# A change to a kernel

A Trainium2 kernel in raw Bass. Each change is traced through the code before it is run; then its result is given, and at the end why.

## The inputs

From the reference program:

~~~python
kernel_name = 'mk_sandwich_d1_jaxref_r4_9863d5'
~~~

The reference program's inputs, by name, type and shape:

~~~text
L0_attn_hidden_states: float32 [2, 2048, 1024]
L0_attn_w_qkv: float32 [1536, 1024]
L0_attn_b_qkv: float32 [1536]
L0_attn_w_dense: float32 [1024, 1024]
L0_attn_b_dense: float32 [1024]
L0_ffn_W_base: float32 [1024, 1024]
L0_ffn_b_base: float32 [1024]
L0_ffn_W_router: float32 [8, 1024]
L0_ffn_A: float32 [8, 16, 1024]
L0_ffn_B: float32 [8, 1024, 16]
~~~

## The kernel

This version passes the check below. Parts that the changes do not touch are left out, as marked.

~~~python
from contextlib import ExitStack
import numpy as np
import concourse.bass as bass
from concourse import mybir
F32 = mybir.dt.float32
F32R = mybir.dt.float32r
BF16 = mybir.dt.bfloat16
ALU = mybir.AluOpType
ACT = mybir.ActivationFunctionType
AX = mybir.AxisListType
P = 128
BATCH, SEQ, HID = 2, 2048, 1024
HEADS, GROUPS = 32, 8
HD = HID // HEADS
QPG = HEADS // GROUPS
EXPERTS, RANK = 8, 16
ER = EXPERTS * RANK
KC = HID // P
TG = 512
NTG = BATCH * SEQ // TG
TPG = TG // P
UPB = SEQ // TG
QK_TILES = GROUPS + GROUPS * HD // P
BLOCK, LOCAL, VERT = 64, 16, 8
BPT = P // BLOCK
LT = LOCAL // BPT
EPS = 1e-5
SM_SCALE = 1.0 / HD
NEG = -1.0e30
CREDIT = 16
def max_segments(tile):
    end = (tile + 1) * P
    if tile < LT:
        start, pieces = 0, []
        while end - start > 0:
            width = (end - start) % 512 or 512
            pieces.append((start, width))
            start += width
        return pieces
    start = (tile - LT) * P + BLOCK
    return [(start, BLOCK)] + [(start + BLOCK + i * 512, 512) for i in range(2)]
def has_vertical(tile):
    return tile > (VERT - 1) // BPT + LT
def edge_is_vertical(tile):
    return (BPT * (tile - LT) + 2) % VERT == 0
def steps_of(unit):
    first = unit * TPG
    last = first + TPG - 1
    steps = []
    for key in range(0, last + 1):
        lo = max(key, first)
        full = min(key + LT - 1, last)
        start = (lo - first) * P
        mid = max(full - first + 1, 0) * P if full >= lo else start
        end = mid
        if first <= key + LT <= last:
            end = mid + (P if edge_is_vertical(key + LT) else BLOCK)
        if (BPT * key + 2) % VERT == 0 and has_vertical(last) and key + LT < last:
            end = TG
        if end > start:
            steps.append((key, start, mid, end))
# ... lines 62 to 67 stand in the diff
        ps = lambda name: ctx.enter_context(nc.psum_tensor(name, [P, 512], F32))
        sem = lambda name: ctx.enter_context(nc.semaphore(name))
        wqk = sb("wqk", [P, KC, QK_TILES * P])
        wv = sb("wv", [P, KC, GROUPS * HD])
        bqk = sb("bqk", [P, QK_TILES])
        bv = sb("bv", [P, GROUPS * HD])
        idn = sb("idn_p", [P, P])
        xin = sb("xin", [P, TPG, HID])
        stats = sb("stats_p", [P, TPG, 2, 6])
        mean_var = sb("mean_var_p", [P, TPG, 2])
        var_eps = sb("var_eps_p", [P, TPG])
        minus_half = sb("minus_half_p", [P, TPG])
        rstd = sb("rstd_p", [P, TPG])
        xn = [sb(f"xn{i}", [P, HID]) for i in range(2)]
        x_t = [sb(f"x_t{i}", [P, KC, TG]) for i in range(2)]
        cos_sin = [sb(f"cos_sin{i}", [P, 2, TG]) for i in range(2)]
        raw = [sb(f"raw{i}", [P, TG]) for i in range(2)]
        swapped = [sb(f"swapped{i}", [P, TG]) for i in range(2)]
        with_cos = [sb(f"with_cos{i}", [P, TG]) for i in range(2)]
        with_sin = [sb(f"with_sin{i}", [P, TG]) for i in range(2)]
        turned = [sb(f"turned{i}", [P, TG]) for i in range(2)]
        hi = [sb(f"hi{i}", [P, TG], F32R) for i in range(2)]
        lo = [sb(f"lo{i}", [P, TG], F32R) for i in range(2)]
        v_sb = [sb(f"v_sb{i}", [P, GROUPS * HD]) for i in range(2)]
        ps_t = [ps(f"ps_t{i}") for i in range(2)]
        ps_qk = [ps(f"ps_qk{i}") for i in range(4)]
        ps_v = [ps(f"ps_v{i}") for i in range(2)]
        passed = sem("passed_p")
        weights_in = sem("weights_in")
        consts_in = sem("consts_in")
        wv_in = sem("wv_in")
        x_in = [sem(f"x_in{t}") for t in range(TPG)]
        rope_in = [sem(f"rope_in{i}") for i in range(2)]
        stats_done = sem("stats_done")
        aggr_done = sem("aggr_done")
        eps_done = sem("eps_done")
        rstd_done = sem("rstd_done")
        xn_done = sem("xn_done")
        tr_done = sem("tr_done")
        xt_done = sem("xt_done")
        qk_done = sem("qk_done")
        raw_done = sem("raw_done")
        swap_done = sem("swap_done")
        cos_done = sem("cos_done")
        sin_done = sem("sin_done")
        turned_done = sem("turned_done")
        hi_done = sem("hi_done")
        lo_done = sem("lo_done")
        vps_done = sem("vps_done")
        v_done = sem("v_done")
        qk_stored = [sem(f"qk_stored{i}") for i in range(2)]
        v_stored = [sem(f"v_stored{i}") for i in range(2)]
        def x_tile(n, t):
# ... lines 121 to 134 left out
        def _(sp):
# ... lines 136 to 138 left out
            sp.dma_start(idn[:], ident).then_inc(consts_in, 16)
# ... lines 140 to 150 left out
            def body(n, j, last):
                if not last:
                    sp.dma_start(cos_sin[1 - j][:], rope[bass.ds(n + 1, 1)].rearrange("o p a s -> (o p) a s")
                                 ).then_inc(rope_in[1 - j], 16)
                for r in range(QK_TILES):
# ... lines 156 to 164 left out
                    if r in MOVE_AT and not last and not (isinstance(n, int) and n + 2 > LAST):
                        t = MOVE_AT.index(r)
# ... lines 167 to 177 left out
        def _(pool):
# ... lines 179 to 186 left out
            def body(n, j, last):
                pool.wait_ge(rope_in[j], table_loads(n, j))
                if not last:
# ... lines 190 to 198 left out
        def _(act):
            act.sem_inc(raw_done, CREDIT)
            act.sem_inc(xt_done, CREDIT)
            def move(n, t, buf):
                for half in range(2):
                    act.wait_ge(tr_done, (n * TPG + t) * 2 + half + 1)
                    act.activation(x_t[buf][:, half * 4:half * 4 + 4, t * P:(t + 1) * P],
                                   ps_t[half][:].rearrange("p (k s) -> p k s", k=4),
                                   ACT.Copy).then_inc(xt_done, 1)
# ... lines 208 to 210 left out
            def body(n, j, last):
                def split_hi(r):
# ... lines 213 to 215 left out
                    act.activation(hi[r % 2][:], turned[r % 2][:], ACT.Copy,
                                   scale=SM_SCALE if r < GROUPS else 1.0).then_inc(hi_done, 1)
                for r in range(QK_TILES + 2):
# ... lines 219 to 226 left out
                    if r in MOVE_AT and not last:
                        move(n + 1, MOVE_AT.index(r), 1 - j)
            loop_groups(act, body)
        @block.vector
        def _(dve):
# ... lines 232 to 235 left out
            def group_stats(n):
                for t in range(TPG):
                    dve.wait_ge(x_in[t], (n + 1) * 16)
                    for half in range(2):
                        last = dve.bn_stats(stats[:, t, half, :], xin[:, t, half * 512:(half + 1) * 512])
                    last.then_inc(stats_done, 1)
                for t in range(TPG):
                    dve.wait_ge(stats_done, n * TPG + t + 1)
                    dve.sem_inc(passed, 1)
                    last = dve.bn_aggr(mean_var[:, t, :], stats[:, t].rearrange("p a b -> p (a b)"))
                last.then_inc(aggr_done, 1)
# ... lines 247 to 259 left out
            def body(n, j, last):
                dve.wait_ge(rope_in[j], table_loads(n, j))
                if not last:
                    group_stats(n + 1)
                for r in range(QK_TILES + 3):
# ... lines 265 to 274 left out
                    if r >= 3:
                        q = r - 3
                        dve.wait_ge(hi_done, n * QK_TILES + q + 1)
                        dve.scalar_tensor_tensor(lo[q % 2][:], turned[q % 2][:],
# ... lines 279 to 281 left out
                    if 1 <= r <= QK_TILES:
# ... lines 283 to 286 left out
                        dve.tensor_tensor(turned[(r - 1) % 2][:], with_cos[(r - 1) % 2][:],
                                          with_sin[(r - 1) % 2][:], ALU.add).then_inc(turned_done, 1)
                    if r in NORM_AT and not last:
                        normalise(n + 1, NORM_AT.index(r))
# ... lines 291 to 297 left out
        def _(pe):
            def transposes(n, t):
                pe.wait_ge(xn_done, n * TPG + t + 1)
                for half in range(2):
                    pe.wait_ge(xt_done, (n * TPG + t - 1) * 2 + half + 1 + CREDIT)
                    for c in range(4):
                        k = half * 4 + c
                        last = pe.transpose(ps_t[half][:, c * P:(c + 1) * P],
                                            xn[t % 2][:, k * P:(k + 1) * P], idn[:])
                    last.then_inc(tr_done, 1)
# ... lines 308 to 312 left out
            def body(n, j, last):
                pe.wait_ge(xt_done, (n + 1) * TPG * 2 + CREDIT)
                for r in range(QK_TILES):
# ... lines 316 to 321 left out
                    if r in MOVE_AT and not last:
                        transposes(n + 1, MOVE_AT.index(r))
# ... lines 324 to 330 left out
def attend(nc, masks, ident, q_hi, q_lo, k_hi, k_lo, v_in, o_out, sum_out, finish_weights):
    STEPS = [steps_of(u) for u in range(UPB)]
    NS = [len(s) for s in STEPS]
    CHUNKS = [[(tl, h, c) for h in range(QPG) for tl in range(TPG)
               for c in range(len(max_segments(u * TPG + tl)))] for u in range(UPB)]
    NCH = [len(c) for c in CHUNKS]
    UNITS = 2 * UPB
    step0 = [sum(NS[w % UPB] for w in range(u)) for u in range(UNITS + 1)]
    chunk0 = [sum(NCH[w % UPB] for w in range(u)) for u in range(UNITS + 1)]
    fixes = [[s for s in STEPS[u] if s[0] >= u * TPG or s[3] > s[2]] for u in range(UPB)]
    fix0 = [sum(len(fixes[w % UPB]) * QPG for w in range(u)) for u in range(UNITS + 1)]
    BODY_STEPS, BODY_CHUNKS, BODY_FIXES = step0[-1], chunk0[-1], fix0[-1]
    assert BODY_STEPS % 2 == 0 and all(n % 2 == 0 for n in NCH)
    BODIES = BATCH * GROUPS // 2
    with ExitStack() as ctx:
        sb = lambda name, shape, dt=F32: ctx.enter_context(nc.sbuf_tensor(name, shape, dt))
        ps = lambda name: ctx.enter_context(nc.psum_tensor(name, [P, 512], F32))
        sem = lambda name: ctx.enter_context(nc.semaphore(name))
        kp = [sb(f"kp{i}", [P, SEQ], F32R) for i in range(2)]
        qp = [sb(f"qp{i}", [P, QPG, TG], F32R) for i in range(4)]
        v1 = [sb(f"v1_{i}", [P, SEQ // P, 2 * HD]) for i in range(2)]
        probs = [[sb(f"probs{i}_{h}", [P, TG]) for h in range(QPG)] for i in range(2)]
        part_max = sb("part_max", [P, QPG * TPG, 3])
        neg_max = [sb(f"neg_max{i}", [P, QPG * TPG]) for i in range(2)]
        max_row = [sb(f"max_row{i}", [QPG * TPG, P], F32R) for i in range(2)]
        o_sb = [sb(f"o_sb{i}", [P, 2, TG]) for i in range(2)]
        idn = sb("idn_a", [P, P])
        idn_bf = sb("idn_bf", [P, P], BF16)
        mask_f = sb("mask_f", [P, P + BLOCK])
        mask_bf = sb("mask_bf", [P, P + BLOCK], BF16)
        ps_max = [ps(f"ps_max{i}") for i in range(2)]
        ps_s = [ps(f"ps_s{h}") for h in range(QPG)]
        ps_o = [ps(f"ps_o{i}") for i in range(2)]
        passed = sem("passed_a")
        consts_in = sem("consts_in_a")
        consts_bf = sem("consts_bf")
        ones_set = sem("ones_set")
        q_in = [sem(f"q_in{i}") for i in range(4)]
        k_in = [sem(f"k_in{i}") for i in range(2)]
        v_in_s = [sem(f"v_in{i}") for i in range(2)]
        row_in = [sem(f"row_in{i}") for i in range(2)]
        chunk_done = sem("chunk_done")
        reduced = sem("reduced")
        neg_done = sem("neg_done")
        rowt_done = sem("rowt_done")
        row_done = sem("row_done")
        scores_done = sem("scores_done")
        exp_done = sem("exp_done")
        fix_done = sem("fix_done")
        pv_done = sem("pv_done")
        o_done = sem("o_done")
        o_stored = [sem(f"o_stored{i}") for i in range(2)]
        weights3_in = sem("weights3_in")
        block = ctx.enter_context(nc.Block())
        def body_groups(n):
            b = n >> 2
            if not isinstance(n, int):
                b.max_val = BATCH - 1
            return b, (n & 3) * 2
        def load_q(sp, n, u):
            b, g = body_groups(n)
            blk = (b * UPB + u % UPB) * GROUPS + g + u // UPB
            for part, src in ((0, q_hi), (1, q_hi), (2, q_lo)):
                sp.dma_start(qp[u % 4][part * HD:(part + 1) * HD].bitcast(F32),
                             src[bass.ds(blk, 1)].rearrange("o (h d) s -> (o d) h s", h=QPG).bitcast(F32)
                             ).then_inc(q_in[u % 4], 16)
        def load_kv(sp, n, j):
            b, g = body_groups(n)
            for part, src in ((0, k_hi), (1, k_lo), (2, k_hi)):
                sp.dma_start(kp[j][part * HD:(part + 1) * HD].rearrange("d (n s) -> d n s", n=UPB).bitcast(F32),
                             src.rearrange("(n g) d s -> n g d s", g=GROUPS)[bass.ds(b * UPB, UPB), bass.ds(g + j, 1)]
                             .rearrange("n o d s -> (o d) n s").bitcast(F32)
                             ).then_inc(k_in[j], 16)
# ... lines 404 to 436 stand in the diff
            body(BODIES - 1, True)
        @block.sync
        def _(sp):
            for i in range(2):
                sp.sem_inc(row_in[i], CREDIT)
                sp.sem_inc(o_stored[i], CREDIT)
            sp.dma_start(idn[:], ident).then_inc(consts_in, 16)
            sp.dma_start(mask_f[:], masks).then_inc(consts_in, 16)
            def put_row(u, n):
                sp.wait_ge(row_done, n * UNITS + u + 1 + CREDIT)
                sp.dma_start(qp[u % 4][3 * HD:3 * HD + 1].bitcast(F32), max_row[u % 2][:].bitcast(F32)
                             ).then_inc(row_in[u % 2], 16)
            def store_o(n, u):
                sp.wait_ge(o_done, (n * UNITS + u + 1) * 2 + CREDIT)
                b, g = body_groups(n)
                blk = (b * UPB + u % UPB) * GROUPS + g + u // UPB
                for hh in range(2):
                    for dst, first, size in ((o_out, 0, HD), (sum_out, HD, 1)):
                        sp.dma_start(dst[bass.ds(blk, 1)].rearrange("o (i h d) s -> h (o d) i s", i=2, h=2)[hh],
                                     o_sb[u % 2][hh * 2 * HD + first:hh * 2 * HD + first + size]
                                     ).then_inc(o_stored[u % 2], 16)
            load_kv(sp, 0, 0)
# ... lines 459 to 479 stand in the diff
            loop_bodies(sp, body)
            for i in range(2):
                sp.wait_ge(o_stored[i], CREDIT + BODIES * UNITS // 2 * 64)
        @block.gpsimd
        def _(pool):
            for j in range(2):
                pool.memset(v1[j][:, :, HD:2 * HD], 1.0).then_inc(ones_set, 1)
            def body(n, last):
                for u in range(UNITS):
                    for s, (key, start, mid, end) in enumerate(STEPS[u % UPB]):
                        step = step0[u] + s
                        if (key, start, mid, end) not in fixes[u % UPB]:
                            continue
                        for h in range(QPG):
                            pool.wait_ge(exp_done, (n * BODY_STEPS + step) * QPG + h + 1)
                            pool.sem_inc(passed, 1)
                            p = probs[step % 2][h]
                            if key >= (u % UPB) * TPG:
                                pool.affine_select(out=p[:, start:start + P], in_=p[:, start:start + P],
                                                   compare_op=ALU.is_ge, fill=0.0, base=0,
                                                   pattern=[[1, P]], channel_multiplier=-1
                                                   ).then_inc(fix_done, 1)
                            else:
                                pool.affine_select(out=p[:, mid:end], in_=p[:, mid:end],
                                                   compare_op=ALU.is_ge, fill=0.0, base=-BLOCK,
                                                   pattern=[[0, end - mid]], channel_multiplier=1
                                                   ).then_inc(fix_done, 1)
            loop_bodies(pool, body)
        @block.scalar
        def _(act):
            act.sem_inc(row_done, CREDIT)
# ... lines 511 to 543 stand in the diff
        def _(dve):
            dve.sem_inc(reduced, CREDIT)
            dve.sem_inc(neg_done, CREDIT)
            dve.wait_ge(consts_in, 32)
            dve.tensor_copy(idn_bf[:], idn[:]).then_inc(consts_bf, 1)
# ... lines 549 to 584 stand in the diff
                start, width = segs[seg]
                k = kp[(u // UPB) % 2]
                bank = ps_max[c % 2]
                if c == 0:
                    pe.wait_ge(q_in[u % 4], n * 96 + (u // 4 + 1) * 48)
                    if u % UPB == 0:
                        pe.wait_ge(k_in[(u // UPB) % 2], n * 48 + (u // UNITS + 1) * 48)
                if row_unit is not None:
                    pe.wait_ge(row_done, n * UNITS + row_unit + 1 + CREDIT)
                pe.wait_ge(reduced, n * BODY_CHUNKS + first_chunk(u) + c - 1 + CREDIT)
                diag = seg == len(segs) - 1
                edge = tile >= LT and seg == 0 and not edge_is_vertical(tile)
                lhs = qp[u % 4][0:3 * HD, h, tl * P:(tl + 1) * P]
                if seg == 0 and has_vertical(tile):
                    vert = (VERT - 1) * BLOCK
                    step = start - vert
                    rhs = k[0:3 * HD, vert:vert + 2 * step].rearrange("p (a b) -> p a b", a=2)[:, :, 0:BLOCK]
                    mm = pe.matmul(bank[:, 0:2 * BLOCK], lhs, rhs, start=True, stop=not edge)
                    at = BLOCK
                else:
                    mm = pe.matmul(bank[:, 0:width], lhs, k[0:3 * HD, start:start + width],
                                   start=True, stop=not (edge or diag))
                    at = 0
                if edge:
                    mm = pe.matmul(bank[:, at:at + BLOCK], idn_bf[:], mask_bf[:, P:P + BLOCK],
                                   start=False, stop=True)
                if diag:
# ... lines 612 to 621 stand in the diff
                j, step = (u // UPB) % 2, u // UNITS * BODY_STEPS + step0[u % UNITS] + s
                if s == 0:
                    pe.wait_ge(row_in[u % 2], (n * (UNITS // 2) + u // 2 + 1) * 16 + CREDIT)
                if step > 0:
                    pe.wait_ge(exp_done, (n * BODY_STEPS + step - 1) * QPG + h + 1)
                pe.matmul(ps_s[h][:, start:end], kp[j][0:3 * HD + 1, key * P:(key + 1) * P],
                          qp[u % 4][0:3 * HD + 1, h, start:end], start=True, stop=True
                          ).then_inc(scores_done, 1)
            def context(u, s, h, n):
                key, start, mid, end = STEPS[u % UPB][s]
                if (key, start, mid, end) in fixes[u % UPB]:
                    before = len([x for x in STEPS[u % UPB][:s] if x in fixes[u % UPB]])
                    pe.wait_ge(fix_done, n * BODY_FIXES + fix0[u] + before * QPG + h + 1)
                pe.wait_ge(exp_done, (n * BODY_STEPS + step0[u] + s) * QPG + h + 1)
                if s == 0:
                    if u % UPB == 0:
                        pe.wait_ge(v_in_s[u // UPB], n * 16 + 16)
                    pe.wait_ge(o_done, (n * UNITS + u - 1) * 2 + h // 2 + 1 + CREDIT)
                rows = slice((h % 2) * 2 * HD, (h % 2 + 1) * 2 * HD)
                mm = pe.matmul(ps_o[h // 2][rows, start:end], v1[(u // UPB) % 2][:, key, :],
# ... lines 642 to 691 stand in the diff
    with ExitStack() as ctx:
        sb = lambda name, shape, dt=F32: ctx.enter_context(nc.sbuf_tensor(name, shape, dt))
        ps = lambda name, width=512: ctx.enter_context(nc.psum_tensor(name, [P, width], F32))
        sem = lambda name: ctx.enter_context(nc.semaphore(name))
        two = lambda name, shape: [sb(f"{name}{i}", shape) for i in range(2)]
        idn = sb("idn_f", [P, P])
        bd, bb = sb("bd", [P, HID]), sb("bb", [P, HID])
        rev = sb("rev", [P, EXPERTS])
        minus_half = sb("minus_half_f", [P, 1])
        ctx_t, inv, xt = two("ctx_t", [P, KC, P]), two("inv", [P, KC, P]), two("x_res", [P, HID])
        a_sb, y_sb, x1 = two("a_sb", [P, HID]), two("y_sb", [P, HID]), two("x1_", [P, HID])
        xn2, x2_t = two("xn2_", [P, HID]), two("x2_t", [P, KC, P])
        f_sb, z_sb, out_sb = two("f_sb", [P, HID]), two("z_sb", [P, HID]), two("out_sb", [P, HID])
        stats = [two(f"stats{k}_", [P, 2, 6]) for k in range(3)]
        mean_var = [two(f"mean_var{k}_", [P, 2]) for k in range(3)]
        var_eps = [two(f"var_eps{k}_", [P, 1]) for k in range(3)]
        rstd = [two(f"rstd{k}_", [P, 1]) for k in range(3)]
        shift = [two(f"shift{k}_", [P, 1]) for k in range(3)]
        logits, top, first, second = (two(f"{k}_", [P, EXPERTS]) for k in ("logits", "top", "first", "second"))
        score, best = two("score", [P, EXPERTS]), two("best", [P, 1])
        gap, expo, half, w1, w2 = (two(f"{k}_", [P, 1]) for k in ("gap", "expo", "half", "w1", "w2"))
        comb, hw, hw_t = two("comb", [P, EXPERTS]), two("hw", [P, ER]), two("hw_t", [P, P])
        ps_d, ps_f = ps("ps_d", HID), ps("ps_f", HID)
        ps_x = [ps(f"ps_x{i}") for i in range(2)]
        ps_ra, ps_h = ps("ps_ra"), ps("ps_h")
        passed = sem("passed_f")
        consts_in = sem("consts_in_f")
        sums_in = sem("sums_in")
        sums_inv = sem("sums_inv")
        inv_kept = sem("inv_kept")
        half_set = sem("half_set")
        o_loaded = [sem(f"o_loaded{i}") for i in range(2)]
        inv_loaded = [sem(f"inv_loaded{i}") for i in range(2)]
        x_loaded = [sem(f"x_loaded{i}") for i in range(2)]
        out_stored = [sem(f"out_stored{i}") for i in range(2)]
        ctx_done = sem("ctx_done")
        dense_done = sem("dense_done")
        a_done = sem("a_done")
        eps_done = [sem(f"eps_done{k}") for k in range(3)]
        rstd_done = [sem(f"rstd_done{k}") for k in range(3)]
        shift_done = [sem(f"shift_done{k}") for k in range(3)]
        y_done = sem("y_done")
        x1_done = sem("x1_done")
        xn2_done = sem("xn2_done")
        x2_turned = sem("x2_turned")
        x2_moved = sem("x2_moved")
        ra_done = sem("ra_done")
        gap_done = sem("gap_done")
        expo_done = sem("expo_done")
        hw_done = sem("hw_done")
        hwt_turned = sem("hwt_turned")
        hwt_done = sem("hwt_done")
        ffn_done = sem("ffn_done")
# ... lines 745 to 758 left out
        def _(sp):
# ... lines 760 to 762 left out
            sp.dma_start(idn[:], ident).then_inc(consts_in, 16)
# ... lines 764 to 770 left out
            def load(n, t):
# ... lines 772 to 776 left out
                for h in range(QPG):
# ... lines 778 to 795 left out
        def _(pool):
# ... lines 797 to 818 left out
        def _(act):
            act.sem_inc(x2_moved, CREDIT)
            act.sem_inc(hwt_done, CREDIT)
            def affine(k, src, dst, n, t, done):
                n, i = n + t // TPG, t % 2
                act.wait_ge(shift_done[k], n * TPG + t % TPG + 1)
                act.activation(dst[i][:], src[i][:], ACT.Identity, bias=shift[k][i][:],
                               scale=rstd[k][i][:]).then_inc(done, 1)
            affine(0, a_sb, y_sb, 0, 0, y_done)
            def body(n, t, rest):
                i = t % 2
                for half_ in range(2):
                    act.wait_ge(x2_turned, (n * TPG + t) * 2 + half_ + 1)
                    act.activation(x2_t[i][:, half_ * 4:half_ * 4 + 4, :],
                                   ps_x[half_][:].rearrange("p (k s) -> p k s", k=4), ACT.Copy
# ... lines 834 to 837 left out
                act.activation(hw_t[i][:], ps_h[:, 0:P], ACT.Copy).then_inc(hwt_done, 1)
# ... lines 839 to 844 left out
        def _(dve):
# ... lines 846 to 848 left out
            count = [0]
            def link(ins, n):
                ins.then_inc(chain if n is not None else chain_first, 1)
                count[0] += 1
                if n is None:
                    dve.wait_ge(chain_first, count[0])
                else:
                    dve.wait_ge(chain, n * LINKS_PER_BODY + count[0])
# ... lines 857 to 892 left out
            def router(n, t):
# ... lines 894 to 898 left out
                def one_hot(dst, values, value):
                    link(dve.scalar_tensor_tensor(score[i][:], values, value, rev[:],
                                                  op0=ALU.is_equal, op1=ALU.mult), n)
                    link(dve.reduce_max(best[i][:], score[i][:], AX.X), n)
                    link(dve.tensor_scalar(dst[i][:], score[i][:], best[i][:], None, ALU.is_equal), n)
                one_hot(first, logits[i][:], top[i][:, 0:1])
                link(dve.scalar_tensor_tensor(logits[i][:], first[i][:], -3.0e38, logits[i][:],
# ... lines 906 to 910 left out
                link(dve.tensor_scalar(half[i][:], expo[i][:], 1.0, 0.5, ALU.add, ALU.mult), n)
                link(dve.reciprocal(w1[i][:], half[i][:]), n)
                link(dve.tensor_tensor(w2[i][:], w1[i][:], expo[i][:], ALU.mult), n)
                link(dve.tensor_scalar(comb[i][:], first[i][:], w1[i][:], None, ALU.mult), n)
# ... lines 915 to 937 left out
            def body(n, t, rest):
                if t == 0:
                    count[0] = 0
# ... lines 941 to 948 left out
                assert t < TPG - 1 or rest == 0 or count[0] == LINKS_PER_BODY, count
            loop_tiles(dve, body)
        @block.tensor
        def _(pe):
# ... lines 953 to 965 left out
            def body(n, t, rest):
# ... lines 967 to 970 left out
                for half_ in range(2):
                    pe.wait_ge(x2_moved, (tile - 1) * 2 + half_ + 1 + CREDIT)
                    for c in range(4):
                        k = half_ * 4 + c
                        mm = pe.transpose(ps_x[half_][:, c * P:(c + 1) * P],
                                          xn2[i][:, k * P:(k + 1) * P], idn[:])
# ... lines 977 to 989 left out
                pe.transpose(ps_h[:, 0:P], hw[i][:], idn[:]).then_inc(hwt_turned, 1)
# ... lines 991 to 996 left out
def build(nc, x, w_qk, b_qk, w_v, b_v, w_dense, b_dense, w_base, b_base, w_ra, b_lora, rope, ident,
          masks, rev_index, out):
    kept = lambda name, shape, dt: nc.dram_tensor(name, shape, dt, kind="Internal").ap()
    q_hi, q_lo = (kept(f"q_{k}", [NTG * GROUPS, QPG * HD, TG], F32R) for k in ("hi", "lo"))
    k_hi, k_lo = (kept(f"k_{k}", [NTG * GROUPS, HD, TG], F32R) for k in ("hi", "lo"))
    v_all = kept("v_all", [BATCH * SEQ, GROUPS * HD], F32)
    o_all = kept("o_all", [NTG * GROUPS, QPG * HD, TG], F32)
    sums = kept("sums", [NTG * GROUPS, QPG, TG], F32)
    inv_sums = kept("inv_sums", [NTG * GROUPS, QPG, TG], F32)
    k_tiles = [k.rearrange("(a g) d s -> a (g d) s", g=P // HD) for k in (k_hi, k_lo)]
    project(nc, x, w_qk, b_qk, w_v, b_v, rope, ident, q_hi, q_lo, k_tiles[0], k_tiles[1], v_all)
    with ExitStack() as ctx:
        sb = lambda name, shape: ctx.enter_context(nc.sbuf_tensor(name, shape, F32))
# ... lines 1010 to 1014 left out
        loads.append((bl[:], b_lora))
        attend(nc, masks, ident, q_hi, q_lo, k_hi, k_lo, v_all, o_all, sums, loads)
        finish(nc, (wd, wb, wra, bl), x, b_dense, b_base, rev_index, ident, o_all, sums, inv_sums, out)
def rope_table():
    half = np.arange(0, HD, 2, dtype=np.float32) / np.float32(HD)
    inv_freq = (np.float32(1.0) / np.power(np.float32(1000000.0), half)).astype(np.float32)
# ... lines 1021 to 1027 left out
def kernel(L0_attn_hidden_states, L0_attn_w_qkv, L0_attn_b_qkv, L0_attn_w_dense, L0_attn_b_dense,
# ... lines 1029 to 1032 left out
    w = arr(L0_attn_w_qkv).reshape(GROUPS, QPG + 2, HD, HID)
    b = arr(L0_attn_b_qkv).reshape(GROUPS, QPG + 2, HD)
    w_qk = np.concatenate([w[:, :QPG].reshape(-1, HID), w[:, QPG].reshape(-1, HID)]).T
    b_qk = np.concatenate([b[:, :QPG].reshape(-1), b[:, QPG].reshape(-1)]).reshape(QK_TILES, P).T
    lora_a = arr(L0_ffn_A).reshape(ER, HID)
    masks = np.zeros((P, P + BLOCK), np.float32)
    masks[:, :P][np.triu_indices(P, 1)] = NEG
    masks[P // 2:, P:] = NEG
    given = {
# ... lines 1042 to 1044 left out
        "w_v": w[:, QPG + 1].reshape(-1, HID).T,
        "b_v": b[:, QPG + 1].reshape(-1),
# ... lines 1047 to 1057 left out
    given = {k: np.ascontiguousarray(v) for k, v in given.items()}
    nc = bacc.Bacc("TRN2", target_bir_lowering=False, num_devices=1)
    aps = [nc.dram_tensor(f"{k}_dram", v.shape, F32, kind="ExternalInput").ap() for k, v in given.items()]
    out = nc.dram_tensor("out_dram", [BATCH * SEQ, HID], F32, kind="ExternalOutput").ap()
    build(nc, *aps, out)
    result = run_bass_kernel_spmd(nc, [{f"{k}_dram": v for k, v in given.items()}], core_ids=[0])
    return result.results[0]["out_dram"].reshape(BATCH, SEQ, HID)
~~~

## The check

Each version is built for the chip and then run in the instruction-level simulator with its race detector on. The run must end, and the outputs must be finite and agree with the reference within bounds. A version can fail by a data race, a semaphore race, a deadlock, NaN or inf, wrong values, a read of memory that it has not written, or a refusal by the build. The simulator fills memory that was never written with NaN and refuses most reads of bytes that still belong to an earlier tile.

## Change 1, to the kernel above

~~~diff
--- before.py
+++ after.py
@@ -62,6 +62,57 @@
     steps.sort(key=lambda s: (s[0] != first, s[0]))
     assert steps[0][1] == 0 and steps[0][2] == TG
     return steps
+def bank_width(tile, seg):
+    width = max_segments(tile)[seg][1]
+    return width + BLOCK if seg == 0 and has_vertical(tile) else width
+SLOTS = 6
+def interleave(steps, chunks):
+    LEAD, FIXED_STEP, FIXED_CHUNK = 0.44, 250, 60
+    places, now = [], 0
+    for u in range(UPB):
+        for s, (_, start, _, end) in enumerate(steps[u]):
+            span = end - start + FIXED_STEP
+            places += [(now + span * slot / SLOTS, u, s, slot) for slot in range(SLOTS)]
+            now += span
+    cost = [bank_width(u * TPG + tl, seg) + FIXED_CHUNK for u in range(UPB) for tl, _, seg in chunks[u]]
+    order = [(u, c) for u in range(UPB) for c in range(len(chunks[u]))]
+    slots = [[[[] for _ in range(SLOTS)] for _ in steps[u]] for u in range(UPB)]
+    rows = [{} for _ in range(UPB)]
+    first, spent = [], 0
+    waiting = []
+    def place(time):
+        wrap = time < 0
+        time += now if wrap else 0
+        index = next(i for i, p in enumerate(places) if p[0] >= time or i == len(places) - 1)
+        return wrap, places[index][1:]
+    for (u, c), width in zip(order, cost):
+        time = (spent / sum(cost) - LEAD) * now
+        spent += width
+        wrap, (pu, ps, slot) = place(time)
+        slots[pu][ps][slot].append((u + (UPB if wrap else 0), c))
+        if c == len(chunks[u]) - 1:
+            waiting.append((time + now / 60, u))
+        if wrap:
+            first.append(("chunk", u, c))
+    both = [(time - now, u, s, slot, True) for time, u, s, slot in places] + [(*p, False) for p in places]
+    for time, unit in waiting:
+        _, u, s, _, wrap = next(p for p in both if p[0] >= time and p[3] == 0 and p[2] + 1 < len(steps[p[1]]))
+        assert s not in rows[u]
+        rows[u][s] = unit + (UPB if wrap else 0)
+    base = [sum(len(c) for c in chunks[:u]) for u in range(UPB)]
+    base += [base[u] + sum(len(c) for c in chunks) for u in range(UPB)]
+    for u in range(UPB):
+        for s in rows[u]:
+            later = [x for pu in range(u, UPB) for ps in range(s if pu == u else 0, len(steps[pu]))
+                     for sl in slots[pu][ps] for x in sl]
+            later = later or [(x[0] + UPB, x[1]) for x in slots[0][0][0]]
+            unit, c = later[0]
+            rows[u][s] = (rows[u][s], base[unit] + c)
+    turned = sorted((r[0] - UPB, r[1] - base[UPB]) for row in rows for r in row.values() if r[0] >= UPB)
+    for unit, count in reversed(turned):
+        at = [i for i, e in enumerate(first) if e[0] == "chunk" and base[e[1]] + e[2] == count]
+        first.insert(at[0] if at else len(first), ("row", unit, count))
+    return slots, rows, first
 def project(nc, x, w_qk, b_qk, w_v, b_v, rope, ident, q_hi, q_lo, k_hi, k_lo, v_out):
     with ExitStack() as ctx:
         sb = lambda name, shape, dt=F32: ctx.enter_context(nc.sbuf_tensor(name, shape, dt))
@@ -404,33 +455,16 @@
             sp.dma_start(v1[j][:, :, 0:HD],
                          v_in[bass.ds(b * SEQ, SEQ), bass.ds((g + j) * HD, HD)].rearrange("(t p) d -> p t d", p=P)
                          ).then_inc(v_in_s[j], 16)
-        EARLY = 4
-        HEAD = EARLY + 12
-        STREAM = [[(2, EARLY, HEAD)], [(1, HEAD, NCH[2])], [(1, 0, NCH[3])],
-                  [(1, 0, NCH[0]), (2, 0, NCH[1]), (3, 0, EARLY)]]
-        ROWS = [[], [(1, NCH[2] - HEAD)], [(1, NCH[3])],
-                [(1, NCH[0] + EARLY), (2, NCH[0] + NCH[1] + EARLY)]]
-        def plan_of(v):
-            stream = [(ahead, c) for ahead, a, z in STREAM[v] for c in range(a, z)]
-            steps = NS[v] if not ROWS[v] else NS[v] - 2
-            weight = [end - start for _, start, _, end in STEPS[v][:steps]]
-            rows, done, slots = {}, 0, []
-            left = list(ROWS[v])
-            for s in range(NS[v]):
-                if left and s < NS[v] - 1 and done >= left[0][1] and s not in rows:
-                    rows[s] = left.pop(0)[0]
-                upto = len(stream) * sum(weight[:s + 1]) // sum(weight)
-                take = stream[done:upto - upto % 2]
-                done += len(take)
-                slots.append([take[i * len(take) // 4:(i + 1) * len(take) // 4] for i in range(4)])
-            assert done == len(stream) and not left, (v, done, left)
-            return slots, rows
-        PLANS = [plan_of(v) for v in range(UPB)]
-        def bank_width(tile, seg):
-            width = max_segments(tile)[seg][1]
-            return width + BLOCK if seg == 0 and has_vertical(tile) else width
         def first_chunk(u):
             return u // UNITS * BODY_CHUNKS + chunk0[u % UNITS]
+        slots, rows, first = interleave(STEPS, CHUNKS)
+        def chunks_in(u, last):
+            return [(w + u - u % UPB, c) for step in slots[u % UPB] for slot in step for w, c in slot
+                    if not (last and w + u - u % UPB >= UNITS)]
+        def rows_in(u, last):
+            ahead = u // UPB * (BODY_CHUNKS // 2)
+            return {s: (w + u - u % UPB, count + ahead) for s, (w, count) in rows[u % UPB].items()
+                    if not (last and w + u - u % UPB >= UNITS)}
         def loop_bodies(eng, body):
             with eng.Fori(0, BODIES - 1) as n:
                 body(n, False)
@@ -459,21 +493,21 @@
             for u in range(3):
                 load_q(sp, 0, u)
             load_kv(sp, 0, 1)
-            put_row(0, 0)
-            put_row(1, 0)
+            for what, unit, _ in first:
+                if what == "row":
+                    put_row(unit, 0)
             def body(n, last):
                 for u in range(UNITS):
                     if not (last and u + 3 >= UNITS):
                         sp.wait_ge(scores_done, (n * BODY_STEPS + step0[u]) * QPG + CREDIT)
                         load_q(sp, n + (u + 3) // UNITS, (u + 3) % UNITS)
                     if u == UPB and not last:
-                        sp.wait_ge(pv_done, n * BODY_STEPS + step0[UPB] + CREDIT)
+                        sp.wait_ge(pv_done, (n * BODY_STEPS + step0[UPB]) * 2 + CREDIT)
                         load_kv(sp, n + 1, 0)
                     if u > 0:
                         store_o(n, u - 1)
-                    if not (last and u + 1 == UNITS):
-                        for ahead, _ in ROWS[u % UPB]:
-                            put_row(u + ahead, n)
+                    for unit, _ in rows_in(u, last).values():
+                        put_row(unit, n)
                 store_o(n, UNITS - 1)
                 if not last:
                     load_kv(sp, n + 1, 1)
@@ -511,33 +545,37 @@
             act.sem_inc(o_done, CREDIT)
             for dst, src in finish_weights:
                 act.dma_start(dst, src).then_inc(weights3_in, 16)
-            def row(u, n):
+            def row(u, n, bank):
                 act.wait_ge(rowt_done, n * UNITS + u + 1)
                 act.wait_ge(row_in[u % 2], (n * (UNITS // 2) + u // 2) * 16 + CREDIT)
-                act.activation(max_row[u % 2][:], ps_max[0][0:QPG * TPG, 0:P], ACT.Copy
+                act.activation(max_row[u % 2][:], ps_max[bank][0:QPG * TPG, 0:P], ACT.Copy
                                ).then_inc(row_done, 1)
-            def out(u, n):
-                act.wait_ge(pv_done, n * BODY_STEPS + step0[u + 1] + CREDIT)
-                act.wait_ge(o_stored[u % 2], (n * (UNITS // 2) + u // 2) * 64 + CREDIT)
-                for i in range(2):
-                    act.activation(o_sb[u % 2][:, i, :], ps_o[i][:], ACT.Copy).then_inc(o_done, 1)
-            row(0, 0)
-            row(1, 0)
+            def out(u, n, i):
+                act.wait_ge(pv_done, (n * BODY_STEPS + step0[u + 1]) * 2 - 1 + i + CREDIT)
+                if i == 0:
+                    act.wait_ge(o_stored[u % 2], (n * (UNITS // 2) + u // 2) * 64 + CREDIT)
+                act.activation(o_sb[u % 2][:, i, :], ps_o[i][:], ACT.Copy).then_inc(o_done, 1)
+            for what, unit, count in first:
+                if what == "row":
+                    row(unit, 0, count % 2)
             def body(n, last):
                 for u in range(UNITS):
-                    final = last and u + 1 == UNITS
+                    turned = rows_in(u, last)
                     for s, (key, start, mid, end) in enumerate(STEPS[u % UPB]):
                         step = step0[u] + s
-                        act.wait_ge(pv_done, n * BODY_STEPS + step - 1 + CREDIT)
                         for h in range(QPG):
+                            if h % 2 == 0:
+                                act.wait_ge(pv_done, (n * BODY_STEPS + step - 2) * 2 + h // 2 + 1 + CREDIT)
                             act.wait_ge(scores_done, (n * BODY_STEPS + step) * QPG + h + 1 + CREDIT)
                             act.activation(probs[step % 2][h][:, start:end], ps_s[h][:, start:end],
                                            ACT.Exp).then_inc(exp_done, 1)
-                            if h == 0 and s - 1 in PLANS[u % UPB][1] and not final:
-                                row(u + PLANS[u % UPB][1][s - 1], n)
-                        if s == 0 and u > 0:
-                            out(u - 1, n)
-                out(UNITS - 1, n)
+                            if h == 0 and s - 1 in turned:
+                                unit, count = turned[s - 1]
+                                row(unit, n, count % 2)
+                            if s == 0 and u > 0 and h % 2:
+                                out(u - 1, n, h // 2)
+                out(UNITS - 1, n, 0)
+                out(UNITS - 1, n, 1)
             loop_bodies(act, body)
             act.wait_ge(weights3_in, 16 * len(finish_weights))
         @block.vector
@@ -549,36 +587,34 @@
             dve.tensor_copy(mask_bf[:], mask_f[:]).then_inc(consts_bf, 1)
             for j in range(2):
                 dve.memset(kp[j][3 * HD:3 * HD + 1, :].bitcast(F32), 1.0).then_inc(ones_set, 1)
-            def maxima(u, n, a, z):
-                if a == 0:
+            def maxima(u, n, c):
+                if c == 0:
                     dve.wait_ge(neg_done, n * UNITS + u + CREDIT)
                 chunk_n = n * BODY_CHUNKS + first_chunk(u)
-                for c in range(a, z):
-                    tl, h, seg = CHUNKS[u % UPB][c]
-                    width = bank_width((u % UPB) * TPG + tl, seg)
-                    dve.wait_ge(chunk_done, chunk_n + c + 1)
-                    dve.reduce_max(part_max[:, h * TPG + tl, seg:seg + 1], ps_max[c % 2][:, 0:width],
-                                   AX.X).then_inc(reduced, 1)
-                if z == NCH[u % UPB]:
+                tl, h, seg = CHUNKS[u % UPB][c]
+                width = bank_width((u % UPB) * TPG + tl, seg)
+                dve.wait_ge(chunk_done, chunk_n + c + 1)
+                dve.reduce_max(part_max[:, h * TPG + tl, seg:seg + 1], ps_max[c % 2][:, 0:width],
+                               AX.X).then_inc(reduced, 1)
+                if c == NCH[u % UPB] - 1:
                     n_seg = len(max_segments((u % UPB) * TPG))
-                    dve.wait_ge(reduced, chunk_n + z + CREDIT)
+                    dve.wait_ge(reduced, chunk_n + c + 1 + CREDIT)
                     dve.wait_ge(row_done, n * UNITS + u - 1 + CREDIT)
                     dve.tensor_reduce(neg_max[u % 2][:], part_max[:, :, 0:n_seg], AX.X, ALU.max,
                                       negate=True).then_inc(neg_done, 1)
-            maxima(0, 0, 0, NCH[0])
-            maxima(1, 0, 0, NCH[1])
-            maxima(2, 0, 0, EARLY)
+            for what, unit, c in first:
+                if what == "chunk":
+                    maxima(unit, 0, c)
             def body(n, last):
                 for u in range(UNITS):
-                    if not (last and u + 1 == UNITS):
-                        for ahead, a, z in STREAM[u % UPB]:
-                            maxima(u + ahead, n, a, z)
+                    for unit, c in chunks_in(u, last):
+                        maxima(unit, n, c)
             loop_bodies(dve, body)
         @block.tensor
         def _(pe):
             pe.sem_inc(scores_done, CREDIT)
             pe.sem_inc(pv_done, CREDIT)
-            def chunk(u, c, n, row_unit=None):
+            def chunk(u, c, n, row_unit):
                 tl, h, seg = CHUNKS[u % UPB][c]
                 tile = (u % UPB) * TPG + tl
                 segs = max_segments(tile)
@@ -612,10 +648,11 @@
                     mm = pe.matmul(bank[:, width - P:width], idn_bf[:], mask_bf[:, 0:P],
                                    start=False, stop=True)
                 mm.then_inc(chunk_done, 1)
-            def turn_row(u, n, chunks):
+            def turn_row(u, n, count, last):
                 pe.wait_ge(neg_done, n * UNITS + u + 1 + CREDIT)
-                pe.wait_ge(reduced, n * BODY_CHUNKS + chunks - 1 + CREDIT)
-                pe.transpose(ps_max[0][0:QPG * TPG, 0:P], neg_max[u % 2][:], idn[:]
+                pe.wait_ge(reduced, n * BODY_CHUNKS + (min(count, BODY_CHUNKS + 1) if last else count)
+                           - 1 + CREDIT)
+                pe.transpose(ps_max[count % 2][0:QPG * TPG, 0:P], neg_max[u % 2][:], idn[:]
                              ).then_inc(rowt_done, 1)
             def scores(u, s, h, n):
                 key, start, mid, end = STEPS[u % UPB][s]
@@ -642,50 +679,47 @@
                                probs[(step0[u] + s) % 2][h][:, start:end],
                                start=(s == 0), stop=(s == NS[u % UPB] - 1), skip_group_check=True,
                                tile_position=(0, (h % 2) * 2 * HD))
-                if h == QPG - 1:
+                if h % 2:
                     mm.then_inc(pv_done, 1)
             pe.wait_ge(consts_bf, 2)
             pe.wait_ge(ones_set, 4)
-            for c in range(NCH[0]):
-                chunk(0, c, 0)
-            for c in range(NCH[1]):
-                if c == EARLY:
-                    turn_row(0, 0, first_chunk(1) + c)
-                chunk(1, c, 0, 0 if c == EARLY else None)
-            for c in range(EARLY):
-                chunk(2, c, 0)
-            turn_row(1, 0, first_chunk(2) + EARLY)
+            row_unit = None
+            for what, unit, c in first:
+                if what == "row":
+                    turn_row(unit, 0, c, False)
+                    row_unit = unit
+                else:
+                    chunk(unit, c, 0, row_unit)
+                    row_unit = None
             for h in range(QPG):
                 scores(0, 0, h, 0)
+            row_before = row_unit
             def body(n, last):
-                row_unit = 1
+                row_unit = row_before
                 for u in range(UNITS):
-                    final = last and u + 1 == UNITS
-                    slots, rows = PLANS[u % UPB]
+                    turned = rows_in(u, last)
                     for s in range(NS[u % UPB]):
-                        for slot in range(4):
-                            for h in (slot // 2 * 2, slot // 2 * 2 + 1):
-                                if slot % 2:
-                                    context(u, s, h, n)
-                                elif s + 1 < NS[u % UPB]:
+                        for half in range(2):
+                            for h in (half * 2, half * 2 + 1):
+                                if s + 1 < NS[u % UPB]:
                                     scores(u, s + 1, h, n)
-                                elif not final:
+                                elif not (last and u + 1 == UNITS):
                                     scores(u + 1, 0, h, n)
-                            if final:
-                                continue
-                            if slot == 0 and s in rows:
-                                row_unit = u + rows[s]
-                                ahead, c = next(x for sl in plan_after(u, s) for x in sl)
-                                turn_row(row_unit, n, first_chunk(u + ahead) + c)
-                            for ahead, c in slots[s][slot]:
-                                chunk(u + ahead, c, n, row_unit)
-                                row_unit = None
-            def plan_after(u, s):
-                for later in range(UPB):
-                    for step, slots in enumerate(PLANS[(u + later) % UPB][0]):
-                        if later or step >= s:
-                            for slot in slots:
-                                yield [(later + ahead, c) for ahead, c in slot]
+                                if h == 0 and s in turned:
+                                    row_unit = turned[s][0]
+                                    turn_row(row_unit, n, turned[s][1], last)
+                                row_unit = chunks(u, slots[u % UPB][s][half * 3 + h % 2], n, last, row_unit)
+                            context(u, s, half * 2, n)
+                            context(u, s, half * 2 + 1, n)
+                            row_unit = chunks(u, slots[u % UPB][s][half * 3 + 2], n, last, row_unit)
+                assert last or row_unit == row_before
+            def chunks(u, some, n, last, row_unit):
+                for w, c in some:
+                    unit = w + u - u % UPB
+                    if not (last and unit >= UNITS):
+                        chunk(unit, c, n, row_unit)
+                        row_unit = None
+                return row_unit
             loop_bodies(pe, body)
 def finish(nc, weights, x, b_dense, b_base, rev_index, ident, o_in, sum_in, inv_dram, out):
     w_dense, w_base, w_ra, b_lora = weights
~~~

### Trace

1. Hunks in order.
 - `interleave`, the global `bank_width` and SLOTS=6 replace STREAM/ROWS/plan_of. They give placement of chunks and row turns, plus the prelude list `first`.
 - `chunks_in` and `rows_in` are new.
 - SP: prelude put_rows come from `first`; the pv_done wait is doubled; put_row follows `rows_in`.
 - ACT: `row` takes a bank; `out` is split by i; the exp wait is per half.
 - DVE: `maxima` takes one chunk.
 - PE: `turn_row` uses `ps_max[count % 2]`; pv_done is incremented at h=1 and h=3; six slots per step.

2. Steps per unit are 4, 8, 12, 13, so a half has 37 steps and BODY_STEPS = 74. Spans plus 250 each give unit starts 0, 2280, 7608, 15024 and `now` = 23202. Chunks are 16, 32, 48, 48, so BODY_CHUNKS = 288. Costs 6080, 15232, 20288, 21312 total 62912, a scale of 0.3688. Less 0.44·now = 10209, chunk times are: u0 -10209..-7967, u1 ..-2349, u2 ..5133, u3 ..12993.

3. Row turns, each at last chunk time + 387.
 - u0: -7791, i.e. 15411 wrapped. The next slot-0 place is unit 3 s=1 (15786), so unit 4.
 - u1: 21029, unit 3 s=10 (21684), so unit 5.
 - u2: 5309, unit 1 s=4 (5328).
 - u3: 13169, unit 2 s=9 (13506).
 All keys differ, so `assert s not in rows[u]` holds. Slot spacing is at most 127, below 387, so the last chunk of a unit is issued before its row turn. `neg_done` is therefore reachable.

4. Could a chunk need a q tile not yet loaded? Unit 6 chunks run in unit 3 from 20853, and `load_q` of u+3 = 6 is issued in SP unit 3 after only `scores_done` of step0[3]. Unit 3 chunks start in unit 1 and were loaded in unit 0. `qp[(u+3)%4]` held unit u-1, whose chunks and scores precede that count. Unit 8 uses `n*96 + (8//4+1)*48`, the third load of q_in[0]. Closed.

5. kp/v1: `load_kv(n+1, 0)` waits `(n * BODY_STEPS + step0[UPB]) * 2 + CREDIT`. With two increments per step that is all contexts of units 0..3. Chunks of unit 8 start in unit 6 and wait k_in[0]. kp[1] is reloaded after store_o(7), and unit 4 chunks start in unit 2 of the next body. Sound.

6. Bank protocol. Every NCH is even, so `c % 2` equals the parity of the global chunk index. `count` is the index of the first chunk at or after slot 0 of step s, and PE turns the row after scores h=0 and before slot 0. Bank count%2 was last used by chunk count-2; `reduced >= count - 1` covers it. Chunk `count` then waits row_done through `row_unit`, so ACT has read before PE writes. DVE may still read chunk count-1, in the other bank. ACT takes the same `count % 2`. For units 4..7 `ahead` adds 144. No PSUM conflict appears.

7. Does the last body wait for reductions that never come? Row 7 has count = 288 + c, and `min(count, BODY_CHUNKS + 1)` gives a wait of at most 288, all of which exist; it frees either bank. Rows of unit 8 and up are dropped by `rows_in` on SP, ACT and PE alike, and their chunks on PE and DVE alike.

8. Prelude. `turned` is (0, 16+c) and (1, 48+c'). Both chunks are wrapped ones, so `at` finds them and each row is put before its chunk. Chunks follow row 1, so row_before is None. At a body's end unit 10 chunks follow row 9, so row_unit is None again and the assert holds. Loop-body chunks begin exactly where `first` stopped (time >= 0).

9. Deadlock around a row. PE iteration s: scores(s+1,0), turn_row, then a chunk blocked on row_done. ACT performs the row at step s+1 after exp h=0. That needs scores(s+1,0), already issued, the exps of step s, whose scores came in iteration s-1, and pv_done of step s-1 half 0, issued in iteration s-1. The row also waits row_in for row u-2: row 4 needs put_row(2) (SP unit 1), row 5 needs put_row(3) (SP unit 2). Step s+1 exists because of `p[2] + 1 < len(...)`. No cycle.

10. pv_done. The exp of step, half i, waits (step-2)*2+i+1, so probs[step%2] of both heads in that half are consumed. At step 0 the values are 13 and 14, below CREDIT 16. The two contexts of a half are ordered, since MATMULs on TensorE start and complete in program order, as the Trainium skill's TensorE page states; the increment at h=1 thus covers h=0.

11. `out(u, n, i)` waits 2*step0[u+1]-1+i, exactly half i of the last step. ACT reads ps_o[0] while PE may write ps_o[1], separate banks. PE's context at s=0 waits o_done `+ h // 2 + 1`, and ACT does out(u-1, 0) after exp h=1. Those scores are issued before the last contexts of u-1, and the next iteration's scores(·,0) and (·,1) need only exps h=0,1. So PE reaches the context, ACT releases it, no ring. For u=0 the two `out` calls at the end of the preceding body serve. o_sb reuse waits o_stored at i=0, which covers i=1 in ACT order; `store_o` waits for both increments.

12. DVE: neg_max[u%2] is rewritten after row_done of u-2, and part_max after neg_done of u-1. Chunk order on DVE (`chunks_in`) is the slot order of PE. Unit 6's final reduction waits row 4, turned long before.

13. SP order: unit 3 does load_q(6), store_o(2), put_row(4), put_row(5), with dict order 4 then 5. put_row(5) becomes ready at ACT step 11 of unit 3, before scores(5,0). put_row(4) rewrites partition 96 of qp[0] after unit 0's scores.

14. Names: `first` in store_o and `rows` in context are locals of nested functions; `chunks` on PE is defined before loop_bodies runs. Replacing values of existing dict keys while iterating is legal. No operand kind is new; the transpose only changes bank.

15. Weighing: no fault was found. The riskiest new access is the row transpose into ps_max[count % 2], closed by the wait on `reduced` at count-1 and the row_done wait of the next chunk. Next comes the split `out`, closed by `(... step0[u + 1]) * 2 - 1 + i + CREDIT`. The forecast is that the version passes.

Verdict before the run: it passes the check (chance of passing: 90 in 100).

### Result

The version passed the check.

## Why change 1 passed

A near version deadlocked:

~~~text
DeadlockException: Deadlock detected!
simulate(): machine quiescent with 7 timeline(s) still parked — deadlock:
  Core 0: PE waits for SP, SP waits for ACT, ACT waits for PE.
  The program has branches, so an instruction said to be still to come may never run.
  Core 0: PE is stuck at I-19218 (FusedRegOps, just before kernel.py:664): row_in1 (Sem144) is 32 and must be >= 48. SP I-3159 (DMACopy, kernel.py:481) adds 16 on each pass of its loop, and SP is stuck in that loop at I-18935; 7 more instructions would add to it.
[cut]
~~~

From that version to this one:

~~~diff
--- before.py
+++ after.py
@@ -68,5 +68,5 @@
 SLOTS = 6
 def interleave(steps, chunks):
-    LEAD, FIXED_STEP, FIXED_CHUNK = 0.38, 250, 60
+    LEAD, FIXED_STEP, FIXED_CHUNK = 0.44, 250, 60
     places, now = [], 0
     for u in range(UPB):
~~~

The easiest place to break was where `interleave` puts each row turn. `scores(w, 0)` is issued in the last step of unit w-1 and waits `row_in[u % 2]` for row w. So row w must be turned in an earlier PE iteration than that one.

Nothing in the code tests this. `p[2] + 1 < len(steps[p[1]])` only skips a unit's last step and then accepts step 0 of the next unit. `LEAD` = 0.44 keeps the order: row 3 falls due at 13169 and lands in unit 2, s=9 (13506).

With 0.38 every chunk and row comes 1392 later. Row 3 is due at 14561. In unit 2, s=10 (14140) is already past and s=11 (14646) is the excluded last step, so the row goes to unit 3, s=0 (15024). Before that, PE blocks in `scores(3, 0)`, where the wait is (0 + 1 + 1)·16 + 16 = 48. `row_in1` holds 32, which is CREDIT plus `put_row(1)`. This matches the message.

SP is likely at `store_o(2)`, which stands before `put_row(3)` and waits for ACT's `out`. ACT in turn waits for PE's scores. The rule comes from the code, and the message confirms the ring.

On a chip. No chip run of this version is shown, and a pass in the simulator leaves that open.

The trace in hindsight. The forecast was right. Step 3 decided it: it places rows 4, 5, 2 and 3 in unit 3 s=1, unit 3 s=10, unit 1 s=4 and unit 2 s=9. On recount each lies before the step that issues that unit's first scores. Steps 3 and 9 draw less from this than they could. One tests distinct keys, the other the waits of ACT and `row_in`. Neither states that row w must precede `scores(w, 0)`, the very margin that the near version loses. The run settles the doubts on the bank parity in step 6, the capped last-body wait in step 7 and the split `out` in step 11, for the simulator only.

To carry over. When a cost model places work among the steps of an in-order engine, compute each item's step and compare it with the step that issues its first consumer; a filter that skips a unit's last step may push the item past that consumer.
